# Second expert bias carried in the per-block weight row and added by the Vector engine during PSUM evacuation; expert table assembled directly in DRAM

A Trainium2 kernel in raw Bass, reviewed for correctness before it was run.

## The reference

~~~python
import numpy as np
import jax
import jax.numpy as jnp
def _softmax(x, axis=-1):
    return jax.nn.softmax(x, axis=axis)
def _gelu(x):
    return jax.nn.gelu(x, approximate=True)
def _silu(x):
    return jax.nn.silu(x)
def _sigmoid(x):
    return jax.nn.sigmoid(x)
def _layernorm(x, axis=-1, eps=1e-05):
    m = jnp.mean(x, axis=axis, keepdims=True)
    v = jnp.var(x, axis=axis, keepdims=True)
    return (x - m) / jnp.sqrt(v + eps)
def _scatter_add(tgt, idx, src, axis=0):
    return tgt.at[idx].add(src)
def _segment_sum(src, seg, n):
    return jax.ops.segment_sum(src, seg, n)
kernel_name = 'mk_macaron_d1_jaxref_r8_0ead74'
def setup_inputs(seed: int=0):
    np.random.seed(seed)
    _w = jnp.asarray
    def _L0_attn_setup():
        import jax, jax.numpy as jnp
        import numpy as np
        D_MODEL = 128
        EXPAND = 2
        D_STATE = 128
        D_CONV = 4
        HEADDIM = 64
        CHUNK = 64
        D_INNER = EXPAND * D_MODEL
        NHEADS = D_INNER // HEADDIM
        CONV_DIM = D_INNER + 2 * D_STATE
        D_IN_PROJ = 2 * D_INNER + 2 * D_STATE + NHEADS
        EPS = 1e-05
        def _segsum(a):
            T = a.shape[-1]
            cs = jnp.cumsum(a, -1)
            ss = cs[..., :, None] - cs[..., None, :]
            mask = jnp.tril(jnp.ones((T, T), dtype=bool))
            return jnp.where(mask, ss, -jnp.inf)
        def _ssd(xdt, A, Bm, Cm):
            b, l, h, p = xdt.shape
            c = l // CHUNK
            xr = xdt.reshape(b, c, CHUNK, h, p)
            Ar = A.reshape(b, c, CHUNK, h).transpose(0, 3, 1, 2)
            Br = Bm.reshape(b, c, CHUNK, -1)
            Cr = Cm.reshape(b, c, CHUNK, -1)
            Acs = jnp.cumsum(Ar, -1)
            Lmat = jnp.exp(_segsum(Ar))
            Y_diag = jnp.einsum('bcln,bcsn,bhcls,bcshp->bclhp', Cr, Br, Lmat, xr)
            decay_states = jnp.exp(Acs[..., -1:] - Acs)
            states = jnp.einsum('bcln,bhcl,bclhp->bchpn', Br, decay_states, xr)
            A_last = jnp.pad(Acs[..., -1], ((0, 0), (0, 0), (1, 0)))
            decay_chunk = jnp.exp(_segsum(A_last))
            states = jnp.concatenate([jnp.zeros_like(states[:, :1]), states], axis=1)
            new_states = jnp.einsum('bhzc,bchpn->bzhpn', decay_chunk, states)
            prev = new_states[:, :-1]
            Y_off = jnp.einsum('bcln,bchpn,bhcl->bclhp', Cr, prev, jnp.exp(Acs))
            return (Y_diag + Y_off).reshape(b, l, h, p)
        key = jax.random.key(seed)
        ks = jax.random.split(key, 8)
        B, L = (4, 256)
        x = jax.random.normal(ks[0], (B, L, D_MODEL), dtype=jnp.float32)
        W_in = jax.random.normal(ks[1], (D_IN_PROJ, D_MODEL), dtype=jnp.float32) * 0.02
        conv_w = jax.random.normal(ks[2], (CONV_DIM, D_CONV), dtype=jnp.float32) * 0.2
        conv_b = jax.random.normal(ks[3], (CONV_DIM,), dtype=jnp.float32) * 0.02
        dt = jax.random.uniform(ks[4], (NHEADS,), minval=0.001, maxval=0.1)
        dt_bias = (dt + jnp.log(-jnp.expm1(-dt))).astype(jnp.float32)
        A_log = jnp.log(jax.random.uniform(ks[5], (NHEADS,), minval=1.0, maxval=16.0)).astype(jnp.float32)
        Dskip = jnp.ones((NHEADS,), dtype=jnp.float32)
        norm_w = jnp.ones((D_INNER,), dtype=jnp.float32)
        W_out = jax.random.normal(ks[6], (D_MODEL, D_INNER), dtype=jnp.float32) * 0.02
        ln_g = jnp.ones((D_MODEL,), dtype=jnp.float32)
        ln_b = jnp.zeros((D_MODEL,), dtype=jnp.float32)
        return {'x': x, 'W_in': W_in, 'conv_w': conv_w, 'conv_b': conv_b, 'dt_bias': dt_bias, 'A_log': A_log, 'Dskip': Dskip, 'norm_w': norm_w, 'W_out': W_out, 'ln_g': ln_g, 'ln_b': ln_b}
    _L0_attn_in = _L0_attn_setup()
    def _L0_ffn_setup():
        import jax, jax.numpy as jnp
        import numpy as np
        HIDDEN = 128
        NUM_EXPERTS = 8
        TOP_K = 2
        B, S = (4, 128)
        key = jax.random.key(seed)
        ks = jax.random.split(key, 8)
        H, E = (HIDDEN, NUM_EXPERTS)
        sc = lambda fan_in: 1.0 / np.sqrt(fan_in)
        x = jax.random.normal(ks[0], (B, S, H), dtype=jnp.float32)
        Wr = jax.random.uniform(ks[1], (H, E), minval=-sc(H), maxval=sc(H), dtype=jnp.float32)
        br = jax.random.uniform(ks[2], (E,), minval=-sc(H), maxval=sc(H), dtype=jnp.float32)
        W1 = jax.random.uniform(ks[3], (E, H, 2 * H), minval=-sc(H), maxval=sc(H), dtype=jnp.float32)
        b1 = jax.random.uniform(ks[4], (E, 2 * H), minval=-sc(H), maxval=sc(H), dtype=jnp.float32)
        W2 = jax.random.uniform(ks[5], (E, 2 * H, H), minval=-sc(2 * H), maxval=sc(2 * H), dtype=jnp.float32)
        b2 = jax.random.uniform(ks[6], (E, H), minval=-sc(2 * H), maxval=sc(2 * H), dtype=jnp.float32)
        return {'x': x, 'Wr': Wr, 'br': br, 'W1': W1, 'b1': b1, 'W2': W2, 'b2': b2}
    _L0_ffn_in = _L0_ffn_setup()
    _d = {'L0_attn_x': _L0_attn_in['x'], 'L0_attn_W_in': _L0_attn_in['W_in'], 'L0_attn_conv_w': _L0_attn_in['conv_w'], 'L0_attn_conv_b': _L0_attn_in['conv_b'], 'L0_attn_dt_bias': _L0_attn_in['dt_bias'], 'L0_attn_A_log': _L0_attn_in['A_log'], 'L0_attn_Dskip': _L0_attn_in['Dskip'], 'L0_attn_norm_w': _L0_attn_in['norm_w'], 'L0_attn_W_out': _L0_attn_in['W_out'], 'L0_attn_ln_g': _L0_attn_in['ln_g'], 'L0_attn_ln_b': _L0_attn_in['ln_b'], 'L0_ffn_Wr': _L0_ffn_in['Wr'], 'L0_ffn_br': _L0_ffn_in['br'], 'L0_ffn_W1': _L0_ffn_in['W1'], 'L0_ffn_b1': _L0_ffn_in['b1'], 'L0_ffn_W2': _L0_ffn_in['W2'], 'L0_ffn_b2': _L0_ffn_in['b2']}
    _x0 = _d['L0_attn_x']
    _d['L0_attn_x'] = jax.random.normal(jax.random.fold_in(jax.random.key(seed), 1), (32, 256, 128), dtype=_x0.dtype)
    del _x0
    return _d
def reference(L0_attn_x, L0_attn_W_in, L0_attn_conv_w, L0_attn_conv_b, L0_attn_dt_bias, L0_attn_A_log, L0_attn_Dskip, L0_attn_norm_w, L0_attn_W_out, L0_attn_ln_g, L0_attn_ln_b, L0_ffn_Wr, L0_ffn_br, L0_ffn_W1, L0_ffn_b1, L0_ffn_W2, L0_ffn_b2):
    def _L0_attn_ref(x, W_in, conv_w, conv_b, dt_bias, A_log, Dskip, norm_w, W_out, ln_g, ln_b):
        import jax, jax.numpy as jnp
        import numpy as np
        D_MODEL = 128
        EXPAND = 2
        D_STATE = 128
        D_CONV = 4
        HEADDIM = 64
        CHUNK = 64
        D_INNER = EXPAND * D_MODEL
        NHEADS = D_INNER // HEADDIM
        CONV_DIM = D_INNER + 2 * D_STATE
        D_IN_PROJ = 2 * D_INNER + 2 * D_STATE + NHEADS
        EPS = 1e-05
        def _segsum(a):
            T = a.shape[-1]
            cs = jnp.cumsum(a, -1)
            ss = cs[..., :, None] - cs[..., None, :]
            mask = jnp.tril(jnp.ones((T, T), dtype=bool))
            return jnp.where(mask, ss, -jnp.inf)
        def _ssd(xdt, A, Bm, Cm):
            b, l, h, p = xdt.shape
            c = l // CHUNK
            xr = xdt.reshape(b, c, CHUNK, h, p)
            Ar = A.reshape(b, c, CHUNK, h).transpose(0, 3, 1, 2)
            Br = Bm.reshape(b, c, CHUNK, -1)
            Cr = Cm.reshape(b, c, CHUNK, -1)
            Acs = jnp.cumsum(Ar, -1)
            Lmat = jnp.exp(_segsum(Ar))
            Y_diag = jnp.einsum('bcln,bcsn,bhcls,bcshp->bclhp', Cr, Br, Lmat, xr)
            decay_states = jnp.exp(Acs[..., -1:] - Acs)
            states = jnp.einsum('bcln,bhcl,bclhp->bchpn', Br, decay_states, xr)
            A_last = jnp.pad(Acs[..., -1], ((0, 0), (0, 0), (1, 0)))
            decay_chunk = jnp.exp(_segsum(A_last))
            states = jnp.concatenate([jnp.zeros_like(states[:, :1]), states], axis=1)
            new_states = jnp.einsum('bhzc,bchpn->bzhpn', decay_chunk, states)
            prev = new_states[:, :-1]
            Y_off = jnp.einsum('bcln,bchpn,bhcl->bclhp', Cr, prev, jnp.exp(Acs))
            return (Y_diag + Y_off).reshape(b, l, h, p)
        B, L, _ = x.shape
        mu = jnp.mean(x, -1, keepdims=True)
        var = jnp.mean((x - mu) ** 2, -1, keepdims=True)
        xn = (x - mu) * jax.lax.rsqrt(var + EPS) * ln_g + ln_b
        zxbcdt = xn @ W_in.T
        z = zxbcdt[..., :D_INNER]
        xBC = zxbcdt[..., D_INNER:D_INNER + CONV_DIM]
        dt_raw = zxbcdt[..., D_INNER + CONV_DIM:]
        xp = jnp.pad(xBC, ((0, 0), (D_CONV - 1, 0), (0, 0)))
        conv = conv_b + sum((xp[:, k:k + L, :] * conv_w[:, k] for k in range(D_CONV)))
        xBC = jax.nn.silu(conv)
        xs = xBC[..., :D_INNER]
        Bm = xBC[..., D_INNER:D_INNER + D_STATE]
        Cm = xBC[..., D_INNER + D_STATE:]
        dt = jax.nn.softplus(dt_raw + dt_bias)
        A = -jnp.exp(A_log)
        xh = xs.reshape(B, L, NHEADS, HEADDIM)
        y = _ssd(xh * dt[..., None], dt * A, Bm, Cm)
        y = y + Dskip[None, None, :, None] * xh
        y = y.reshape(B, L, D_INNER)
        y = y * jax.nn.silu(z)
        y = y * jax.lax.rsqrt(jnp.mean(y * y, -1, keepdims=True) + EPS) * norm_w
        y = y @ W_out.T
        return y + x
    def _L0_ffn_ref(x, Wr, br, W1, b1, W2, b2):
        import jax, jax.numpy as jnp
        import numpy as np
        HIDDEN = 128
        NUM_EXPERTS = 8
        TOP_K = 2
        B, S = (4, 128)
        B_, S_, H = x.shape
        xf = x.reshape(-1, H)
        logits = xf @ Wr + br
        topk_w, topk_idx = jax.lax.top_k(logits, TOP_K)
        topk_w = jax.nn.softmax(topk_w, axis=-1)
        gate = jnp.sum(jax.nn.one_hot(topk_idx, NUM_EXPERTS, dtype=xf.dtype) * topk_w[..., None], axis=1)
        h = jax.nn.relu(jnp.einsum('th,ehf->etf', xf, W1) + b1[:, None, :])
        y = jnp.einsum('etf,efh->eth', h, W2) + b2[:, None, :]
        out = jnp.einsum('te,eth->th', gate, y)
        return out.reshape(B_, S_, H)
    x = L0_attn_x
    x = x + 0.5 * _L0_ffn_ref(_layernorm(x, axis=-1), L0_ffn_Wr, L0_ffn_br, L0_ffn_W1, L0_ffn_b1, L0_ffn_W2, L0_ffn_b2)
    x = x + _L0_attn_ref(_layernorm(x, axis=-1), L0_attn_W_in, L0_attn_conv_w, L0_attn_conv_b, L0_attn_dt_bias, L0_attn_A_log, L0_attn_Dskip, L0_attn_norm_w, L0_attn_W_out, L0_attn_ln_g, L0_attn_ln_b)
    x = x + 0.5 * _L0_ffn_ref(_layernorm(x, axis=-1), L0_ffn_Wr, L0_ffn_br, L0_ffn_W1, L0_ffn_b1, L0_ffn_W2, L0_ffn_b2)
    return x
_drawn_inputs = setup_inputs
def setup_inputs(seed=0):
    import zlib
    import numpy as np
    out = dict(_drawn_inputs(seed))
    spreads = {'L0_attn_Dskip': (1.0, 0.2),
     'L0_attn_norm_w': (1.0, 0.577),
     'L0_attn_ln_g': (1.0, 0.2),
     'L0_attn_ln_b': (0.0, 0.386)}
    factors = {'L0_attn_dt_bias': 8.0, 'L0_attn_A_log': 8.0, 'L0_ffn_b1': 5.118, 'L0_ffn_b2': 2.844}
    for name, (base, spread) in spreads.items():
        noise = np.random.default_rng([zlib.crc32(name.encode()), seed]).standard_normal(out[name].shape)
        drawn = base * np.exp(spread * noise) if base else spread * noise
        out[name] = jnp.asarray(drawn.astype(out[name].dtype))
    for name, factor in factors.items():
        out[name] = (out[name] * factor).astype(out[name].dtype)
    return out
~~~

## The kernel before

This version passed the check below.

Parts that the change does not touch are left out, as marked.

~~~python
from contextlib import ExitStack
from itertools import chain
import concourse.bass as bass
from concourse import mybir
ALU = mybir.AluOpType
ACT = mybir.ActivationFunctionType
AX = mybir.AxisListType
F32 = mybir.dt.float32
BF16 = mybir.dt.bfloat16
I32 = mybir.dt.int32
ENGINE = mybir.EngineType
P = 128
D = 128
D_INNER = 256
NHEADS = 4
HEADDIM = D_INNER // NHEADS
NSTATE = 128
D_CONV = 4
NEXP = 8
FF = 256
EPS = 1e-5
SEQ = 256
CH = SEQ // P
BW = 4
TW = BW * CH
ROWS_BOUND = (2 * TW * P + NEXP * (P - 1)) // P
GROUP = 4
IN_FLIGHT = 3
RING = GROUP * IN_FLIGHT
NB = -(-ROWS_BOUND // RING) * RING
GROUPS = NB // GROUP
ROUNDS = NB // RING
ZCOL, XCOL, DTCOL = 0, D_INNER, 2 * D_INNER + 2 * NSTATE
NPROJ = DTCOL + NHEADS
MAGIC = 0x5F3759DF
HUGE = 3.0e38
# ... lines 37 to 62 left out
RSQRT_STEPS = 12
DISPATCH_STEPS = 2 * TW + 1 + RSQRT_STEPS + 30
MIX0_STEPS = 3 * TW + 2 * RSQRT_STEPS + 17
SCAN_STEPS = 2 * BW + 1 + RSQRT_STEPS
COMBINE_STEPS = TW
def build_program(nc, x, w_in_t, conv_w, conv_b, dt_bias, a_log, dskip, norm_w, w_out_t,
                  ln_g, ln_b, wr, br, w1, b1, w2, b2, out):
    n_seq = x.shape[0]
    NT = n_seq * SEQ // P
    NW = NT // TW
    assert NT == NW * TW and NW > 4
    x_rows = x.rearrange("b (c p) d -> p (b c) d", p=P)
    out_rows = out.rearrange("b (c p) d -> p (b c) d", p=P)
    sorted_in = [nc.dram_tensor(f"sorted_in{p}", [NB * P, D], F32, kind="Internal").ap() for p in range(2)]
    sorted_out = [nc.dram_tensor(f"sorted_out{p}", [NB * P, D], F32, kind="Internal").ap() for p in range(2)]
    w1_dram = nc.dram_tensor("w1_dram", [NEXP, P, FF + 2], F32, kind="Internal").ap()
    cs_dram = nc.dram_tensor("cs_rows", [CH * BW * NHEADS, P], F32, kind="Internal").ap()
    with ExitStack() as ctx:
        def sb(name, shape, dt=F32):
            return ctx.enter_context(nc.sbuf_tensor(name, shape, dt))
        def sem(name):
            return ctx.enter_context(nc.semaphore(name))
        ident = sb("ident", [P, P])
        upper = sb("upper", [P, P])
        below_bf = sb("below_bf", [P, P], BF16)
        ones = sb("ones", [P, P])
        ones_bf = sb("ones_bf", [P, P], BF16)
        causal = sb("causal", [P, 3, P])
        expert_rev = sb("expert_rev", [P, TW, NEXP])
# ... lines 92 to 96 left out
        w_out_sb = sb("w_out_sb", [P, 2, D])
        conv_w_sb = sb("conv_w_sb", [P, 4, D_CONV])
        conv_b_sb = sb("conv_b_sb", [P, 4])
        dtb_sb = sb("dtb_sb", [P, NHEADS])
        aneg_sb = sb("aneg_sb", [P, NHEADS])
        dskip_sb = sb("dskip_sb", [P, 2])
        normw_sb = sb("normw_sb", [P, 2])
        lng_sb = sb("lng_sb", [P, 1])
        lnb_sb = sb("lnb_sb", [P, 1])
        wr_pad = sb("wr_pad", [P, 64])
        br_sb = sb("br_sb", [P, NEXP])
        w2_sb = sb("w2_sb", [P, 2 * NEXP, D])
        b2_part = [sb(f"b2_part{i}", [1, NEXP * D], BF16) for i in range(3)]
        b2_parts = sb("b2_parts", [3, NEXP, D], BF16)
        X = sb("X", [P, NT, D])
        stats = sb("stats", [P, TW, 6])
        mv = sb("mv", [P, TW, 2])
        rs_v = sb("rs_v", [P, TW])
        rs_i = sb("rs_i", [P, TW], I32)
        rs_h = sb("rs_h", [P, TW])
        rs_t = sb("rs_t", [P, TW])
        rs_y = sb("rs_y", [P, TW], I32)
        mix_stats = sb("mix_stats", [P, TW, 6])
        mix_mv = sb("mix_mv", [P, TW, 2])
        mix_v = sb("mix_v", [P, TW])
        mix_i = sb("mix_i", [P, TW], I32)
# ... lines 123 to 141 left out
        rank = sb("rank", [P, NEXP, TW])
        cmp = sb("cmp", [P, NEXP, TW])
        nblk = sb("nblk", [P, NEXP])
        bend = sb("bend", [P, NEXP])
        bstart = sb("bstart", [P, NEXP])
        bcmp = sb("bcmp", [1, NB, NEXP])
        bsum = sb("bsum", [1, NB])
        pos = sb("pos", [P, 2, TW])
        idx = sb("idx", [P, 2, 2, TW], I32)
        gate = sb("gate", [P, 2, 2, TW])
        block_expert = sb("block_expert", [1, 2, NB], I32)
        xb = sb("xb", [P, RING, D])
        w1b = sb("w1b", [P, RING, FF + 2])
        xbT = sb("xbT", [P, 2, P])
        hb = sb("hb", [P, 2, 2, P])
        yb = sb("yb", [P, RING, D])
        yg = sb("yg", [P, 2, TW, D])
        un = sb("un", [P, TW, D])
        unT = sb("unT", [P, TW * P])
        r1 = sb("r1", [P, TW])
        dtx = sb("dtx", [P, CH, BW, NHEADS])
        dta = sb("dta", [P, CH, BW, NHEADS])
        dte = sb("dte", [P, CH, BW, NHEADS])
        dtu = sb("dtu", [P, CH, BW, NHEADS])
        dtl = sb("dtl", [P, CH, BW, NHEADS])
        dtr = sb("dtr", [P, CH, BW, NHEADS])
        dt_t = sb("dt_t", [P, CH, BW, NHEADS])
        a_t = sb("a_t", [P, CH, BW, NHEADS])
        cs_t = sb("cs_t", [P, CH * BW * NHEADS])
        ncs_t = sb("ncs_t", [P, CH, BW, NHEADS])
        cs_r = sb("cs_r", [CH * BW * NHEADS, P])
        csb = sb("csb", [P, CH, BW * NHEADS, P])
        acc = sb("acc", [P, 3, 2 * SEQ])
        xbc = sb("xbc", [P, 4, BW * SEQ])
        zs = sb("zs", [P, 2, BW * SEQ])
        xdt = sb("xdt", [P, 2, CH, NHEADS, HEADDIM])
        gm = sb("gm", [P, 2, 3, P])
        decay = sb("decay", [P, 2, 3 * NHEADS * P])
        w1_whole = decay[:].rearrange("p j a -> p (j a)")[:, 0:NEXP * (FF + 2)].rearrange("p (e f) -> p e f", e=NEXP)
        w1_rows, w1_bias = w1_whole[:, :, 0:FF], w1_whole[:, :, FF:FF + 2]
        b2_row, b2_rest = (zs[0:1, i, 0:NEXP * D] for i in range(2))
        yz = sb("yz", [P, 2, 2, SEQ])
        sq = sb("sq", [P, 2, 2, SEQ])
        o_sb = sb("o_sb", [P, BW, 2 * D + 2 * 64])
        bank = [ctx.enter_context(nc.psum_tensor(f"bank{i}", [P, 512], F32)) for i in range(8)]
        def per_slot(name):
            return [sem(f"{name}_slot{p}") for p in range(2)]
        def per_group(name):
            return [[sem(f"{name}_slot{p}_group{s}") for s in range(IN_FLIGHT)] for p in range(2)]
        router_loaded = sem("router_loaded")
        weights_loaded = sem("weights_loaded")
        pool_consts = sem("pool_consts")
        pool_fill = sem("pool_fill")
        sorted_zeroed = per_slot("sorted_zeroed")
        fixed_dve = sem("fixed_dve")
        fixed_act = sem("fixed_act")
        b2_split = sem("b2_split")
        w1_stored = sem("w1_stored")
        b2_ready = sem("b2_ready")
        sp_past = sem("sp_past")
        pool_past = sem("pool_past")
        dve_past = sem("dve_past")
        x_loaded = sem("x_loaded")
        d_chain = per_slot("d_chain")
        d_xn = per_slot("d_xn")
        d_T = per_slot("d_T")
        d_xT = per_slot("d_xT")
        d_logits = per_slot("d_logits")
        d_margin = per_slot("d_margin")
        d_exp = per_slot("d_exp")
        d_chosen = per_slot("d_chosen")
# ... lines 213 to 222 left out
        e_Y = per_slot("e_Y")
        e_y = per_slot("e_y")
        gathered = per_slot("gathered")
        c_chain = per_slot("c_chain")
# ... lines 227 to 252 left out
        b_T = sem("b_T")
        b_G = sem("b_G")
        b_xdt = sem("b_xdt")
        b_gm = sem("b_gm")
        b_decay = sem("b_decay")
        b_mix = sem("b_mix")
        b_Y = sem("b_Y")
        b_yz = sem("b_yz")
        b_sq = sem("b_sq")
        b_O = sem("b_O")
        b_o = sem("b_o")
        b_x = sem("b_x")
        WEIGHT_DMAS = 15
        POOL_CONSTS = 10
        def router_ready(eng):
            eng.wait_ge(router_loaded, 16 * 2)
            eng.wait_ge(pool_consts, POOL_CONSTS)
        def consts_ready(eng):
            eng.wait_ge(weights_loaded, 16 * WEIGHT_DMAS)
            eng.wait_ge(pool_consts, POOL_CONSTS)
            eng.wait_ge(fixed_dve, 3)
            eng.wait_ge(fixed_act, 1)
        def step_past(eng, marker):
            eng.sem_inc(marker, 1)
        def expert_of(eng, p, b):
            return nc.values_load(block_expert[0:1, p, b:b + 1], engines=[eng], min_val=0, max_val=NEXP - 1,
                                  skip_runtime_bounds_check_because="the routing's minimum keeps it in 0 to NEXP - 1")
        T_BANKS, H_BANKS, Y_BANKS = ((0,), (0, 1)), (2, 3), ((4,), (4, 5))
        PROJECT_BANKS = (1, 5, 7)
        PROJECT_TILES = [("xBC", i, q) for q in range(2) for i in range(4)] + [("z", m, q) for q in range(2) for m in range(2)]
# ... lines 283 to 286 left out
        LOOP_FROM, LOOP_TO = 2, NW - 2
# ... lines 288 to 299 left out
                step(k)
            with eng.Fori(LOOP_FROM, LOOP_TO) as k:
                step(k)
            for k in range(LOOP_TO, NW - 1):
                step(k)
            last_steps()
        block = ctx.enter_context(nc.Block())
        @block.sync
        def _(sp):
            def load_x(v):
                sp.dma_start(X[:, bass.ds(v * TW, TW), :], x_rows[:, bass.ds(v * TW, TW), :]).then_inc(x_loaded, 16)
            load_x(0)
            sp.wait_ge(pool_fill, 1)
            sp.dma_start(wr_pad[:, 0:NEXP], wr).then_inc(router_loaded, 16)
            sp.dma_start(br_sb[:], br.partition_broadcast(P)).then_inc(router_loaded, 16)
            loads = [
                (w1_rows, w1.rearrange("e h f -> h e f")), (w1_bias, b1),
                (b2_row, b2.rearrange("e d -> (e d)").unsqueeze(0)),
                (lng_sb[:], ln_g), (lnb_sb[:], ln_b),
                (dtb_sb[:], dt_bias.partition_broadcast(P)), (aneg_sb[:], a_log.partition_broadcast(P)),
                (conv_w_sb[:], conv_w), (conv_b_sb[:], conv_b), (normw_sb[:], norm_w),
                (w2_sb[:], w2.rearrange("e (m p) n -> p (e m) n", p=P)),
                (w_in_sb[:], w_in_t), (w_out_sb[:], w_out_t.rearrange("(m p) n -> p m n", p=P)),
                *((dskip_sb[64 * g:64 * g + 64, :], dskip[g].partition_broadcast(64)) for g in range(2)),
            ]
            assert len(loads) == WEIGHT_DMAS
            for dst, src in loads:
                sp.dma_start(dst, src).then_inc(weights_loaded, 16)
            sp.wait_ge(pool_fill, 2)
            zero = yg[:].rearrange("p k i d -> p (k i) d")
            for p in (1, 0):
                rows = sorted_in[p].rearrange("(k p) d -> p k d", p=P)
                for a in range(0, NB, 2 * TW):
                    k = min(2 * TW, NB - a)
                    sp.dma_start(rows[:, a:a + k, :], zero[:, 0:k, :]).then_inc(sorted_zeroed[p], 16)
            sp.wait_ge(weights_loaded, 16 * WEIGHT_DMAS)
            sp.dma_start(w1_dram.rearrange("e h f -> h e f"), w1_whole).then_inc(w1_stored, 16)
            load_x(1)
            sp.wait_ge(w1_stored, 16)
            sp.wait_ge(b2_split, 5)
            for i in range(3):
                sp.dma_start(b2_parts[i:i + 1].rearrange("p e d -> p (e d)"), b2_part[i][:]).then_inc(b2_ready, 16)
            def wait_sp(semaphore, value):
                wait_past(sp, semaphore, value)
                step_past(sp, sp_past)
            def experts_of(p, g):
                return [expert_of(ENGINE.SP, p, GROUP * g + a) for a in range(GROUP)]
            def rows_of(dram, g):
                return dram[g * GROUP * P:(g + 1) * GROUP * P, :].rearrange("(a p) d -> p a d", p=P)
            def load(p, g, experts):
                s = g % IN_FLIGHT
                sp.dma_start(xb[:, GROUP * s:GROUP * s + GROUP, :], rows_of(sorted_in[p], g)).then_inc(xb_loaded[p][s], 16)
                for a, e in enumerate(experts):
                    sp.dma_start(w1b[:, GROUP * s + a, :], w1_dram[bass.ds(e, 1)].rearrange("a h f -> (a h) f")).then_inc(w1_loaded[p][s], 16)
            def store(v, p, g):
                s = g % IN_FLIGHT
                wait_sp(e_y[p], v * NB + GROUP * (g + 1))
                sp.dma_start(rows_of(sorted_out[p], g), yb[:, GROUP * s:GROUP * s + GROUP, :]).then_inc(y_stored[p][s], 16)
            def sources_ready(v, p):
                wait_sp(d_plan[p], v + 1)
# ... lines 360 to 364 left out
            def store_decays(w):
                wait_sp(cs_loaded, 16 * w)
                wait_sp(m_csr, w + 1)
                sp.dma_start(cs_dram, cs_r[:]).then_inc(cs_stored, 16)
            def spread_decays(w):
                wait_sp(cs_stored, 16 * (w + 1))
                sp.dma_start(csb[:].rearrange("p c k l -> p (c k l)"),
                             cs_dram.rearrange("r l -> (r l)").partition_broadcast(P)).then_inc(cs_loaded, 16)
            def store_out(w, p, combines):
                wait_sp(c_x[p], TW * combines)
                sp.dma_start(out_rows[:, bass.ds(w * TW, TW), :],
                             X[:, bass.ds(w * TW, TW), :]).then_inc(out_stored, 16)
            def experts(v, p, next_v, w=None):
                if w is not None:
# ... lines 379 to 429 left out
            store_out(NW - 1, 0, NW)
            sp.wait_ge(out_stored, 16 * NW)
        @block.gpsimd
        def _(pool):
# ... lines 434 to 436 left out
            pool.memset(ones[:], 1.0).then_inc(pool_consts, 1)
            pool.memset(ones_bf[:], 1.0).then_inc(pool_consts, 1)
            pool.memset(causal[:, 1, :], 1.0).then_inc(pool_consts, 1)
            pool.wait_ge(pool_consts, 4)
# ... lines 441 to 470 left out
            def gather(v, p, other):
# ... lines 472 to 476 left out
                for k in range(2):
                    for i in range(TW):
                        pool.indirect_dma_start(
                            out=yg[:, k, i, :], out_offset=None, in_=sorted_out[p],
                            in_offset=bass.IndirectOffsetOnAxis(ap=idx[:, p, k, i:i + 1], axis=0)).then_inc(gathered[p], 16)
            def step(k):
                if has(k - 2):
# ... lines 484 to 503 left out
        def _(act):
# ... lines 505 to 616 left out
            def first_steps():
                finish(route(0, 1))
                act.wait_ge(weights_loaded, 16 * WEIGHT_DMAS)
                act.activation(aneg_sb[:], aneg_sb[:], ACT.Exp).then_inc(fixed_act, 1)
                consts_ready(act)
# ... lines 622 to 627 left out
            ROUTE_AT = (11, 13, 22)
            PROJECT_AT = (1, 3) + tuple(range(5, 23))
            PREPARE_AT = (1, 15, 17, 19, 20, 22)
# ... lines 631 to 639 left out
        def _(pe):
# ... lines 641 to 645 left out
            def route(v, p, used):
# ... lines 647 to 663 left out
                pe.matmul(bank[6][:, 0:64], below_bf[:], by_expert, start=True, stop=True)
                pe.matmul(bank[6][:, 64:128], ones_bf[:], by_expert, start=True, stop=True).then_inc(d_rank[p], 1)
                yield
            def prepare(v, used):
# ... lines 668 to 677 left out
                for i in range(TW):
                    mm = pe.matmul(bank[7][:, 64 * i:64 * i + 64], unT[:, P * i:P * i + P],
                                   w_in_sb[:, NPROJ - 64:NPROJ], start=True, stop=True)
                mm.then_inc(m_dt, 1)
                yield
                pe.wait_ge(m_a, v + 1)
                half = BW * NHEADS
                a_rows = a_t[:].rearrange("p c j h -> p (c j h)")
                pe.matmul(bank[6][:, 0:2 * half], upper[:], a_rows, start=True, stop=False)
                pe.matmul(bank[6][:, half:2 * half], ones[:], a_rows[:, 0:half], start=False,
                          stop=True).then_inc(m_cs, 1)
                yield
                pe.wait_ge(m_cst, v + 1)
                pe.transpose(bank[7][0:2 * half, 0:P], cs_t[:], ident[:]).then_inc(m_csT, 1)
            def banks_free(done):
                for q in range(2):
                    wait_past(pe, e_y[q], NB * done[q])
                wait_past(pe, b_o, BW * done[2])
            def experts(v, p, done, side, at, second=iter(()), second_at=()):
                t_banks, y_banks = T_BANKS[p], Y_BANKS[p]
                pe.wait_ge(d_plan[p], v + 1)
                def turn_x(b):
                    if b % GROUP == 0:
                        pe.wait_ge(xb_loaded[p][b % RING // GROUP], 16 * (ROUNDS * v + b // RING + 1))
                    if b >= len(t_banks):
                        pe.wait_ge(e_xT[p], v * NB + b + 1 - len(t_banks))
                    pe.transpose(bank[t_banks[b % len(t_banks)]][:, 0:P], xb[:, b % RING, :], ident[:]).then_inc(e_T[p], 1)
                def up(b):
                    if b % GROUP == 0:
                        pe.wait_ge(w1_loaded[p][b % RING // GROUP], 16 * GROUP * (ROUNDS * v + b // RING + 1))
                    pe.wait_ge(e_xT[p], v * NB + b + 1)
                    if b >= 2:
                        pe.wait_ge(e_h[p], v * NB + b - 1)
                    for f in range(2):
                        mm = pe.matmul(bank[H_BANKS[b % 2]][:, P * f:P * f + P], w1b[:, b % RING, P * f:P * f + P],
                                       xbT[:, b % 2, :], start=True, stop=True)
                        if f == 0:
                            numbers[b % 2] = expert_of(ENGINE.PE, p, b)
                    mm.then_inc(e_H[p], 1)
                def down(b):
                    e = numbers[b % 2]
                    pe.wait_ge(e_h[p], v * NB + b + 1)
                    if b == 0:
                        banks_free(done)
                    if b >= len(y_banks):
                        pe.wait_ge(e_y[p], v * NB + b + 1 - len(y_banks))
                    y = bank[y_banks[b % len(y_banks)]][:, 0:P]
                    pe.matmul(y, ones_bf[0:3, :],
                              b2_parts[:, bass.ds(e, 1), :].rearrange("p a d -> p (a d)"), start=True, stop=False)
                    for f in range(2):
                        mm = pe.matmul(y, hb[:, b % 2, f, :],
                                       w2_sb[:, bass.ds(2 * e + f, 1), :].rearrange("p a d -> p (a d)"),
                                       start=False, stop=(f == 1))
                    mm.then_inc(e_Y[p], 1)
                numbers = [None, None]
                turn_x(0)
                turn_x(1)
                up(0)
                for b in range(NB):
                    if b + 2 < NB:
                        turn_x(b + 2)
                    if b >= 1:
                        down(b - 1)
                    if b + 1 < NB:
                        up(b + 1)
# ... lines 743 to 747 left out
            def project(w, done):
                banks_free(done)
                pe.wait_ge(m_csr, w + 1)
                for n, (what, i, q) in enumerate(PROJECT_TILES):
# ... lines 752 to 756 left out
                    pe.matmul(bank[PROJECT_BANKS[n % 3]][:], w_in_sb[:, first + P * i:first + P * i + P],
                              unT[:, 512 * q:512 * q + 512], start=True, stop=True).then_inc(ready, 1)
                    yield
            def mixer(w, done, side):
                def sources(j):
# ... lines 762 to 769 left out
                    t = SEQ * j
                    pe.matmul(bank[1][:, 0:SEQ], xbc[:, 2, t:t + P], xbc[:, 3, t:t + SEQ], start=True, stop=True)
                    pe.matmul(bank[1][:, SEQ:SEQ + P], xbc[:, 2, t + P:t + SEQ], xbc[:, 3, t + P:t + SEQ],
                              start=True, stop=True).then_inc(b_G, 1)
                def outputs(j):
                    pe.wait_ge(b_mix, 2 * (BW * w + j + 1))
                    wait_past(pe, b_yz, BW * w + j - 1)
                    first, second = decay_view(decay[:, j % 2, :])
                    for h in range(NHEADS):
                        a = HEADDIM * (h % 2)
                        o = bank[2 + j % 2][a:a + HEADDIM, SEQ * (h // 2):SEQ * (h // 2) + SEQ]
                        pe.matmul(o, xdt[:, j % 2, 0, h, :], first[:, h, :], start=True, stop=False)
                        mm = pe.matmul(o[:, P:SEQ], xdt[:, j % 2, 1, h, :], second[:, h, :], start=False, stop=True)
                    mm.then_inc(b_Y, 1)
                def project_out(j):
# ... lines 785 to 812 left out
                        advance(side)
            def step(k):
                experts(k, 0, (k, k, k), route(k, 1, (k + 1, k, k + 1)), ROUTE_AT, project(k, (k, k, k)), PROJECT_AT)
                side = route(k + 1, 0, (k + 1, k + 1, k + 1)) if has(k + 2) else iter(())
                mixer(k, (k + 1, k, k), side)
                finish(side)
                routed = k + 2 if has(k + 2) else k + 1
                experts(k, 1, (k + 1, k, k + 1), prepare(k + 1, (routed, k + 1, k + 1)), PREPARE_AT)
            def first_steps():
                router_ready(pe)
                finish(route(0, 1, (0, 0, 0)))
                consts_ready(pe)
                pe.wait_ge(b2_ready, 16 * 3)
                experts(0, 1, (0, 0, 0), route(0, 0, (0, 1, 0)), (3, 4, 5, 6))
                experts(0, 0, (0, 1, 0), route(1, 0, (1, 1, 0)), (3, 4, 5, 6))
                finish(prepare(0, (1, 1, 0)))
                finish(project(0, (1, 1, 0)))
                mixer(0, (1, 1, 0), iter(()))
                finish(prepare(1, (2, 1, 1)))
            ROUTE_AT = (10, 12, 14, 19)
            PROJECT_AT = (0, 2, 4, 6, 8, 10, 12, 14, 16, 18, 20, 21)
            PREPARE_AT = (15, 16, 18, 21, 22)
            def last_steps():
                k = NW - 1
                finish(project(k, (k, k, k)))
# ... lines 838 to 843 left out
        def _(dve):
            def rsqrt(ch, bufs):
                v, i, h, t, yi = (b[:] for b in bufs)
                y = yi.bitcast(F32)
                yield from ch.link(dve.tensor_scalar(i, v.bitcast(I32), 1, None, ALU.logical_shift_right))
                yield from ch.link(dve.tensor_scalar(yi, i, -1.0, float(MAGIC), ALU.mult, ALU.add))
                yield from ch.link(dve.tensor_scalar(h, v, -0.5, None, ALU.mult))
                for _ in range(3):
                    yield from ch.link(dve.tensor_tensor(t, y, y, ALU.mult))
                    yield from ch.link(dve.tensor_tensor(t, t, h, ALU.mult))
                    yield from ch.link(dve.scalar_tensor_tensor(y, t, 1.5, y, ALU.add, ALU.mult))
            rs = (rs_v, rs_i, rs_h, rs_t, rs_y)
            prep = (mix_v, mix_i, mix_h, mix_t, mix_y)
            fin = (fin_v, fin_i, fin_h, fin_t, fin_y)
            def x_tile(w, i):
                return X[:, bass.ds(w * TW + i, 1), :].rearrange("p a d -> p (a d)")
            def moments(ch, w, stats, mv, var_eps):
                for i in range(TW):
# ... lines 862 to 868 left out
                ch.settle()
                yield from ch.link(dve.tensor_scalar(var_eps[:], mv[:, :, 1], EPS, None, ALU.add))
            def over_experts(a):
                return a.unsqueeze(2).broadcast_to([P, TW, NEXP])
            def route(v, p, other):
                w = served(v, p)
# ... lines 875 to 883 left out
                for i in range(TW):
                    dve.tensor_scalar(xn[:, p, i, :], x_tile(w, i), mv_[:, i, 0:1], y[:, i:i + 1],
                                      ALU.subtract, ALU.mult).then_inc(d_xn[p], 1)
                    yield
                dve.wait_ge(d_logits[p], v + 1)
# ... lines 889 to 892 left out
                for k in range(2):
# ... lines 894 to 899 left out
                    if k == 0:
                        yield from ch.link(dve.scalar_tensor_tensor(lg2[:], oh[:, 0], -HUGE, lg[:], ALU.mult, ALU.add))
                        src = lg2
                dve.tensor_tensor(chosen[:], oh[:, 0], oh[:, 1], ALU.add).then_inc(d_chosen[p], 1)
                dve.tensor_tensor(dm[:], mx[:, 2, :], mx[:, 0, :], ALU.subtract).then_inc(d_margin[p], 1)
                yield
                def places():
# ... lines 907 to 944 left out
            def combine(v, p):
# ... lines 946 to 953 left out
                for i in range(TW):
                    dve.scalar_tensor_tensor(x_tile(w, i), yg[:, 1, i, :], gate[:, p, 1, i:i + 1],
                                             x_tile(w, i), ALU.mult, ALU.add).then_inc(c_x[p], 1)
                    yield
                dve.wait_ge(c_x[p], TW * (v + 1))
                step_past(dve, dve_past)
                assert ch.k == COMBINE_STEPS
            def prepare(v):
# ... lines 962 to 968 left out
                yield from ch.link(dve.tensor_tensor(mix_v[:], mix_t[:], mix_mv[:, :, 1], ALU.mult))
                yield from ch.link(dve.tensor_scalar(mix_v[:], mix_v[:], EPS, None, ALU.add))
                yield from rsqrt(ch, prep)
                yield from ch.link(dve.tensor_tensor(mix_h[:], r1[:], y, ALU.mult))
                for i in range(TW):
                    dve.tensor_scalar(un[:, i, :], x_tile(v, i), mix_mv[:, i, 0:1], mix_h[:, i:i + 1],
                                      ALU.subtract, ALU.mult).then_inc(m_u, 1)
                    yield
                yield from ch.link(dve.scalar_tensor_tensor(mix_t[:], mix_mv[:, :, 0], -1.0, r1[:], ALU.mult, ALU.mult))
                yield from ch.link(dve.tensor_scalar(mix_v[:], r1[:], 1.0, None, ALU.add))
                dve.wait_ge(m_u, TW * (v + 1))
                for i in range(TW):
                    ch.mark(dve.tensor_scalar(x_tile(v, i), x_tile(v, i), mix_v[:, i:i + 1], mix_t[:, i:i + 1],
                                              ALU.mult, ALU.add))
                    yield
                dve.wait_ge(m_dt, v + 1)
                raw = bank[7][:].rearrange("p (j c f) -> p c j f", j=BW, c=CH)[:, :, :, 64 - NHEADS:64]
                for c in range(CH):
                    ch.mark(dve.tensor_tensor(dtx[:, c], raw[:, c], dtb_sb[:].unsqueeze(1).broadcast_to([P, BW, NHEADS]),
                                              ALU.add))
                yield
                ch.settle()
                dve.scalar_tensor_tensor(dta[:], dtx[:], -1.0, dtx[:], ALU.mult, ALU.max).then_inc(m_abs, 1)
                yield
                dve.wait_ge(m_exp, v + 1)
                dve.tensor_scalar(dtu[:], dte[:], 1.0, None, ALU.add).then_inc(m_one, 1)
                yield
                dve.wait_ge(m_one, v + 1)
                ch.mark(dve.reciprocal(dtr[:], dtu[:]))
                yield from ch.link(dve.tensor_scalar(dta[:], dtu[:], -1.0, None, ALU.add))
                yield from ch.link(dve.scalar_tensor_tensor(dta[:], dta[:], -1.0, dte[:], ALU.mult, ALU.add))
                yield from ch.link(dve.tensor_tensor(dta[:], dta[:], dtr[:], ALU.mult))
                dve.wait_ge(m_log, v + 1)
                yield from ch.link(dve.tensor_tensor(dta[:], dta[:], dtl[:], ALU.add))
                yield from ch.link(dve.scalar_tensor_tensor(dt_t[:], dtx[:], 0.0, dta[:], ALU.max, ALU.add))
                dve.tensor_tensor(a_t[:].rearrange("p c j h -> p (c j) h"), dt_t[:].rearrange("p c j h -> p (c j) h"),
                                  aneg_sb[:].unsqueeze(1).broadcast_to([P, CH * BW, NHEADS]), ALU.mult).then_inc(m_a, 1)
                yield
                dve.wait_ge(m_cs, v + 1)
                wait_past(dve, b_decay, 8 * BW * v)
                sums = bank[6][:, 0:CH * BW * NHEADS]
                dve.tensor_copy(cs_t[:], sums).then_inc(m_cst, 1)
                yield from ch.link(dve.tensor_scalar(ncs_t[:].rearrange("p c j h -> p (c j h)"), sums, -1.0, None,
                                                     ALU.mult))
                step_past(dve, dve_past)
                assert ch.k == MIX0_STEPS, ch.k
            def prepare_weights():
                dve.wait_ge(weights_loaded, 16 * WEIGHT_DMAS)
                dve.wait_ge(fixed_act, 1)
                dve.tensor_scalar(aneg_sb[:], aneg_sb[:], -1.0, None, ALU.mult).then_inc(fixed_dve, 1)
                for m in range(2):
                    dve.tensor_scalar(w_out_sb[:, m, :], w_out_sb[:, m, :], normw_sb[:, m:m + 1], None,
                                      ALU.mult).then_inc(fixed_dve, 1)
                rest = b2_row
                for i in range(3):
                    if i:
                        dve.wait_ge(b2_split, 2 * i - 1)
                        dve.tensor_tensor(b2_rest, rest, b2_part[i - 1][:], ALU.subtract).then_inc(b2_split, 1)
                        dve.wait_ge(b2_split, 2 * i)
                        rest = b2_rest
                    dve.tensor_copy(b2_part[i][:], rest).then_inc(b2_split, 1)
                consts_ready(dve)
            def experts(v, p, done, sides):
                y_banks = Y_BANKS[p]
                def rows(b):
                    dve.wait_ge(e_Y[p], v * NB + b + 1)
                    s = b % RING
                    if b % GROUP == 0 and b >= RING:
                        dve.wait_ge(y_stored[p][s // GROUP], 16 * (ROUNDS * v + b // RING))
                    elif b % GROUP == 0:
                        for q in range(2):
                            wait_past(dve, y_stored[q][s // GROUP], 16 * ROUNDS * done[q])
                    dve.tensor_copy(yb[:, s, :], bank[y_banks[b % len(y_banks)]][:, 0:P]).then_inc(e_y[p], 1)
                for b in range(NB):
                    if b > 0:
                        rows(b)
                    for n in range(max(rate[b] for _, rate in sides)):
                        for side, rate in sides:
                            if n < rate[b]:
                                advance(side)
                    if b == 0:
                        rows(b)
            def convolve(w):
                for q in range(2):
                    for i in range(4):
# ... lines 1054 to 1057 left out
                        for back in range(1, D_CONV):
                            if back > 1:
                                dve.wait_ge(p_older, 16 * w + 2 * k + back - 1)
                            ins = dve.scalar_tensor_tensor(
                                a[:, :, back:], v[:, :, :SEQ - back], conv_w_sb[:, i, D_CONV - 1 - back:D_CONV - back],
                                a[:, :, back:], ALU.mult, ALU.add)
                            ins.then_inc(p_older if back < D_CONV - 1 else p_tap, 1)
                            yield
            def mixer(w, side):
                def weights(j):
                    dve.wait_ge(b_T, BW * w + j + 1)
                    wait_past(dve, b_Y, BW * w + j - 1)
                    dve.tensor_tensor(xdt[:, j % 2], bank[0][:].rearrange("p (c h d) -> p c h d", c=CH, h=NHEADS),
                                      dt_t[:, :, j, :].unsqueeze(3).broadcast_to([P, CH, NHEADS, HEADDIM]),
                                      ALU.mult).then_inc(b_xdt, 1)
                    dve.wait_ge(b_G, BW * w + j + 1)
# ... lines 1074 to 1077 left out
                    dve.wait_ge(b_decay, 8 * (BW * w + j + 1))
                    mixing = decay_view(decay[:, j % 2, :])
                    g = gm[:, j % 2].rearrange("p a l -> p (a l)")
                    for part, cols in ((0, slice(0, SEQ)), (1, slice(SEQ, 3 * P))):
                        n = cols.stop - cols.start
                        dve.scalar_tensor_tensor(mixing[part], mixing[part], 1.0,
                                                 g[:, cols].unsqueeze(1).broadcast_to([P, NHEADS, n]),
                                                 ALU.min, ALU.mult).then_inc(b_mix, 1)
                    advance(side, WEIGHTS_SIDE[j][1])
                def gated(j):
                    dve.wait_ge(b_Y, BW * w + j + 1)
                    wait_past(dve, b_O, BW * w + j - 1)
                    for m in range(2):
                        t = slice(SEQ * j, SEQ * j + SEQ)
                        ch.mark(dve.scalar_tensor_tensor(yz[:, j % 2, m, :], xbc[:, m, t], dskip_sb[:, m:m + 1],
                                                         bank[2 + j % 2][:, SEQ * m:SEQ * m + SEQ], ALU.mult, ALU.add))
                    advance(side, GATED_SIDE[j][0])
                    ch.settle()
# ... lines 1096 to 1106 left out
            def last_norm(w):
# ... lines 1108 to 1114 left out
                for i in range(TW):
                    dve.scalar_tensor_tensor(x_tile(w, i), o_sb[:, i // CH, D * (i % CH):D * (i % CH) + D],
                                             y[:, i:i + 1], x_tile(w, i), ALU.mult, ALU.add).then_inc(b_x, 1)
                    yield
                dve.wait_ge(b_x, TW * (w + 1))
# ... lines 1120 to 1156 left out
            NORM, CHOICE = 2 * TW + 1 + RSQRT_STEPS + TW, 13 + 14
            WEIGHTS_SIDE = ((0, 0), (2, 4), (1, 2), (2, 2))
            GATED_SIDE = ((2, 2), (0, 0), (2, 2), (2, 4))
            assert sum(map(sum, WEIGHTS_SIDE + GATED_SIDE)) == CHOICE
            ROUTE_RATE = [6, 6, 4, 4, 3, 3, 3, 3, 3, 2, 0, 0, 0, 0, 3, 3, 4, 3, 0] + [6] * (NB - 19)
            TAP_RATE = [0, 0] + [2, 1] * 8 + [0] * (NB - 18)
            NORM_RATE = [0] * 10 + [4, 4, 4, 3, 3, 3, 3, 3, 3, 3, 2, 2] + [0] * (NB - 22)
            assert sum(NORM_RATE) == NORM
            PREPARE_RATE = [5] * 4 + [11, 11, 12, 8, 8, 8, 9, 9] + [4] * 6 + [5] * (NB - 18)
# ... lines 1166 to 1182 left out
def kernel(**inputs):
# ... lines 1184 to 1201 left out
    args = {n: nc.dram_tensor(f"in_{n}", v.shape, mybir.dt.from_np(v.dtype), kind="ExternalInput").ap()
            for n, v in arrays.items()}
    out = nc.dram_tensor("out", a["attn_x"].shape, F32, kind="ExternalOutput").ap()
# ... lines 1205 to 1208 left out
~~~

## The change

Each expert's second bias used to enter through a K=3 bf16 matmul on three split parts, which cost preparation work, two semaphores and one extra matmul per block. The change widens each row of `w1_dram` and `w1b` by D columns holding `b2` repeated on every partition, so the bias arrives with the block's first-layer weights. The Vector engine's copy of the result out of PSUM becomes an add of that bias. The table is now built by three DRAM-to-DRAM transfers at the start, so it no longer borrows `decay` and `zs` as staging.

~~~diff
--- before.py
+++ after.py
@@ -74,9 +74,9 @@
     x_rows = x.rearrange("b (c p) d -> p (b c) d", p=P)
     out_rows = out.rearrange("b (c p) d -> p (b c) d", p=P)
     sorted_in = [nc.dram_tensor(f"sorted_in{p}", [NB * P, D], F32, kind="Internal").ap() for p in range(2)]
     sorted_out = [nc.dram_tensor(f"sorted_out{p}", [NB * P, D], F32, kind="Internal").ap() for p in range(2)]
-    w1_dram = nc.dram_tensor("w1_dram", [NEXP, P, FF + 2], F32, kind="Internal").ap()
+    w1_dram = nc.dram_tensor("w1_dram", [NEXP, P, FF + 2 + D], F32, kind="Internal").ap()
     cs_dram = nc.dram_tensor("cs_rows", [CH * BW * NHEADS, P], F32, kind="Internal").ap()
     with ExitStack() as ctx:
         def sb(name, shape, dt=F32):
             return ctx.enter_context(nc.sbuf_tensor(name, shape, dt))
@@ -105,10 +105,8 @@
         lnb_sb = sb("lnb_sb", [P, 1])
         wr_pad = sb("wr_pad", [P, 64])
         br_sb = sb("br_sb", [P, NEXP])
         w2_sb = sb("w2_sb", [P, 2 * NEXP, D])
-        b2_part = [sb(f"b2_part{i}", [1, NEXP * D], BF16) for i in range(3)]
-        b2_parts = sb("b2_parts", [3, NEXP, D], BF16)
         X = sb("X", [P, NT, D])
         stats = sb("stats", [P, TW, 6])
         mv = sb("mv", [P, TW, 2])
         rs_v = sb("rs_v", [P, TW])
@@ -150,9 +148,9 @@
         idx = sb("idx", [P, 2, 2, TW], I32)
         gate = sb("gate", [P, 2, 2, TW])
         block_expert = sb("block_expert", [1, 2, NB], I32)
         xb = sb("xb", [P, RING, D])
-        w1b = sb("w1b", [P, RING, FF + 2])
+        w1b = sb("w1b", [P, RING, FF + 2 + D])
         xbT = sb("xbT", [P, 2, P])
         hb = sb("hb", [P, 2, 2, P])
         yb = sb("yb", [P, RING, D])
         yg = sb("yg", [P, 2, TW, D])
@@ -176,11 +174,8 @@
         zs = sb("zs", [P, 2, BW * SEQ])
         xdt = sb("xdt", [P, 2, CH, NHEADS, HEADDIM])
         gm = sb("gm", [P, 2, 3, P])
         decay = sb("decay", [P, 2, 3 * NHEADS * P])
-        w1_whole = decay[:].rearrange("p j a -> p (j a)")[:, 0:NEXP * (FF + 2)].rearrange("p (e f) -> p e f", e=NEXP)
-        w1_rows, w1_bias = w1_whole[:, :, 0:FF], w1_whole[:, :, FF:FF + 2]
-        b2_row, b2_rest = (zs[0:1, i, 0:NEXP * D] for i in range(2))
         yz = sb("yz", [P, 2, 2, SEQ])
         sq = sb("sq", [P, 2, 2, SEQ])
         o_sb = sb("o_sb", [P, BW, 2 * D + 2 * 64])
         bank = [ctx.enter_context(nc.psum_tensor(f"bank{i}", [P, 512], F32)) for i in range(8)]
@@ -194,11 +189,9 @@
         pool_fill = sem("pool_fill")
         sorted_zeroed = per_slot("sorted_zeroed")
         fixed_dve = sem("fixed_dve")
         fixed_act = sem("fixed_act")
-        b2_split = sem("b2_split")
         w1_stored = sem("w1_stored")
-        b2_ready = sem("b2_ready")
         sp_past = sem("sp_past")
         pool_past = sem("pool_past")
         dve_past = sem("dve_past")
         x_loaded = sem("x_loaded")
@@ -261,9 +254,9 @@
         b_sq = sem("b_sq")
         b_O = sem("b_O")
         b_o = sem("b_o")
         b_x = sem("b_x")
-        WEIGHT_DMAS = 15
+        WEIGHT_DMAS = 12
         POOL_CONSTS = 10
         def router_ready(eng):
             eng.wait_ge(router_loaded, 16 * 2)
             eng.wait_ge(pool_consts, POOL_CONSTS)
@@ -308,14 +301,15 @@
         def _(sp):
             def load_x(v):
                 sp.dma_start(X[:, bass.ds(v * TW, TW), :], x_rows[:, bass.ds(v * TW, TW), :]).then_inc(x_loaded, 16)
             load_x(0)
+            sp.dma_start(w1_dram[:, :, 0:FF].rearrange("e h f -> h e f"), w1.rearrange("e h f -> h e f")).then_inc(w1_stored, 16)
+            sp.dma_start(w1_dram[:, :, FF:FF + 2].rearrange("e h f -> h e f"), b1).then_inc(w1_stored, 16)
+            sp.dma_start(w1_dram[:, :, FF + 2:].rearrange("e h f -> h e f"), b2.partition_broadcast(P)).then_inc(w1_stored, 16)
             sp.wait_ge(pool_fill, 1)
             sp.dma_start(wr_pad[:, 0:NEXP], wr).then_inc(router_loaded, 16)
             sp.dma_start(br_sb[:], br.partition_broadcast(P)).then_inc(router_loaded, 16)
             loads = [
-                (w1_rows, w1.rearrange("e h f -> h e f")), (w1_bias, b1),
-                (b2_row, b2.rearrange("e d -> (e d)").unsqueeze(0)),
                 (lng_sb[:], ln_g), (lnb_sb[:], ln_b),
                 (dtb_sb[:], dt_bias.partition_broadcast(P)), (aneg_sb[:], a_log.partition_broadcast(P)),
                 (conv_w_sb[:], conv_w), (conv_b_sb[:], conv_b), (normw_sb[:], norm_w),
                 (w2_sb[:], w2.rearrange("e (m p) n -> p (e m) n", p=P)),
@@ -331,15 +325,10 @@
                 rows = sorted_in[p].rearrange("(k p) d -> p k d", p=P)
                 for a in range(0, NB, 2 * TW):
                     k = min(2 * TW, NB - a)
                     sp.dma_start(rows[:, a:a + k, :], zero[:, 0:k, :]).then_inc(sorted_zeroed[p], 16)
-            sp.wait_ge(weights_loaded, 16 * WEIGHT_DMAS)
-            sp.dma_start(w1_dram.rearrange("e h f -> h e f"), w1_whole).then_inc(w1_stored, 16)
             load_x(1)
-            sp.wait_ge(w1_stored, 16)
-            sp.wait_ge(b2_split, 5)
-            for i in range(3):
-                sp.dma_start(b2_parts[i:i + 1].rearrange("p e d -> p (e d)"), b2_part[i][:]).then_inc(b2_ready, 16)
+            sp.wait_ge(w1_stored, 16 * 3)
             def wait_sp(semaphore, value):
                 wait_past(sp, semaphore, value)
                 step_past(sp, sp_past)
             def experts_of(p, g):
@@ -721,14 +710,12 @@
                         banks_free(done)
                     if b >= len(y_banks):
                         pe.wait_ge(e_y[p], v * NB + b + 1 - len(y_banks))
                     y = bank[y_banks[b % len(y_banks)]][:, 0:P]
-                    pe.matmul(y, ones_bf[0:3, :],
-                              b2_parts[:, bass.ds(e, 1), :].rearrange("p a d -> p (a d)"), start=True, stop=False)
                     for f in range(2):
                         mm = pe.matmul(y, hb[:, b % 2, f, :],
                                        w2_sb[:, bass.ds(2 * e + f, 1), :].rearrange("p a d -> p (a d)"),
-                                       start=False, stop=(f == 1))
+                                       start=(f == 0), stop=(f == 1))
                     mm.then_inc(e_Y[p], 1)
                 numbers = [None, None]
                 turn_x(0)
                 turn_x(1)
@@ -821,9 +808,8 @@
             def first_steps():
                 router_ready(pe)
                 finish(route(0, 1, (0, 0, 0)))
                 consts_ready(pe)
-                pe.wait_ge(b2_ready, 16 * 3)
                 experts(0, 1, (0, 0, 0), route(0, 0, (0, 1, 0)), (3, 4, 5, 6))
                 experts(0, 0, (0, 1, 0), route(1, 0, (1, 1, 0)), (3, 4, 5, 6))
                 finish(prepare(0, (1, 1, 0)))
                 finish(project(0, (1, 1, 0)))
@@ -1018,16 +1004,8 @@
                 dve.tensor_scalar(aneg_sb[:], aneg_sb[:], -1.0, None, ALU.mult).then_inc(fixed_dve, 1)
                 for m in range(2):
                     dve.tensor_scalar(w_out_sb[:, m, :], w_out_sb[:, m, :], normw_sb[:, m:m + 1], None,
                                       ALU.mult).then_inc(fixed_dve, 1)
-                rest = b2_row
-                for i in range(3):
-                    if i:
-                        dve.wait_ge(b2_split, 2 * i - 1)
-                        dve.tensor_tensor(b2_rest, rest, b2_part[i - 1][:], ALU.subtract).then_inc(b2_split, 1)
-                        dve.wait_ge(b2_split, 2 * i)
-                        rest = b2_rest
-                    dve.tensor_copy(b2_part[i][:], rest).then_inc(b2_split, 1)
                 consts_ready(dve)
             def experts(v, p, done, sides):
                 y_banks = Y_BANKS[p]
                 def rows(b):
@@ -1037,9 +1015,10 @@
                         dve.wait_ge(y_stored[p][s // GROUP], 16 * (ROUNDS * v + b // RING))
                     elif b % GROUP == 0:
                         for q in range(2):
                             wait_past(dve, y_stored[q][s // GROUP], 16 * ROUNDS * done[q])
-                    dve.tensor_copy(yb[:, s, :], bank[y_banks[b % len(y_banks)]][:, 0:P]).then_inc(e_y[p], 1)
+                    dve.tensor_tensor(yb[:, s, :], bank[y_banks[b % len(y_banks)]][:, 0:P], w1b[:, s, FF + 2:],
+                                      ALU.add).then_inc(e_y[p], 1)
                 for b in range(NB):
                     if b > 0:
                         rows(b)
                     for n in range(max(rate[b] for _, rate in sides)):
~~~

## The check

The check is the build for the chip, then a run in the instruction-level simulator with its race detector on. The run must end, and the outputs must be finite and agree with the reference within bounds. The ways it can end:

A. it passes
B. a data race: two accesses to the same memory (SBUF, PSUM or DRAM) that nothing orders, a PSUM bank conflict among them
C. a semaphore race: a wait that different increments can meet, or an increment or clear that is not ordered with a wait and can change what the wait sees
D. deadlock or hang: instructions wait on each other for ever, whether the build finds the cycle, the simulator stops, or the run times out
E. NaN or inf turns up in an output or on the way
F. wrong values: finite, but they differ from the reference by more than the check allows
G. a read of memory that was never written or still holds another tile's data, or an access out of bounds
H. the build refuses the kernel: no space, an operand or instruction that the hardware rules do not allow, or a check of the builder such as low-precision accumulation
I. the chip stops the program with an error

## The review, before the run

**Reuse of `w1b` (least trusted).** The Vector engine is a new and later reader: `dve.tensor_tensor(yb[:, s, :], ..., w1b[:, s, FF + 2:], ALU.add)`. A reload of the slot must now wait for `e_y`; before, the up-projection and the activation that reads the bias columns were enough.
- The loop that issues reloads is not shown.
- `load(p, g, experts)` takes no `v` and holds no wait. `store` begins with `wait_sp(e_y[p], v * NB + GROUP * (g + 1))`.
- The likely order is therefore store group g, then load group g+3 into the same four slots. With NB=24, RING=12 and GROUPS=6, that wait covers exactly the four Vector reads of the group.
- If the hidden loop instead reloads on `e_h`, the result is a race.

**Read after write on `w1b`.** PE waits `w1_loaded` at each group's first `up`, and `down(b)` follows `up(b)` in PE order. `e_Y` increments on the last matmul of `down`, and the Vector engine waits `e_Y >= v*NB+b+1`. The chain is complete.

**Slot match.** The load writes `GROUP*(g%3)+a`, which equals `b % 12` for b = 4g+a. The bias therefore belongs to the same expert that `down` uses for `w2_sb`.

**Table in DRAM.**
- Columns 0:256, 256:258 and 258:386 tile the 386-wide row, so nothing is left unwritten.
- The three writes are unordered but disjoint in bytes. The old `w1_rows` and `w1_bias` loads interleaved the same way in SBUF and passed.
- The shapes agree: [128,8,256], [128,8,2] and [128,8,128]. `b2` is [8,128], and `partition_broadcast(P)` should prepend a zero step. Its other visible uses look one-dimensional, a small build risk.
- Each transfer is about 1024 runs over 16 engines, far from descriptor limits.

**`w1_stored`.** Three increments of 16 meet one wait at 48, with no visible wait at a partial value. SP issues every `w1b` load after it.

**`weights_loaded`.** Two `lng`/`lnb`, two `dtb`/`aneg`, three `conv_w`/`conv_b`/`normw`, `w2`, `w_in`, `w_out` and two `dskip` make 12, matching `WEIGHT_DMAS = 12`; an assert checks it. Visible waits use the constant.

**`x_loaded`.** `load_x(1)` no longer sits behind the `weights_loaded` wait, so it can be in flight with `load_x(0)` on one semaphore. The Trainium skill's DMA page warns that a partial count can be filled by a later transfer. The old code also had no explicit wait on `x_loaded` between the two, so the formal order under this check is probably unchanged. This is the second doubt.

**Removed semaphores.** `b2_split` and `b2_ready` disappear with all their visible increments and waits. The staging they protected in `zs` is gone, and `decay` no longer needs to outlive the table store. No new cycle arises, because SP now waits on less.

**PSUM.** `start=(f == 0)`, `stop=(f == 1)` opens and closes one group per block. PE still waits `e_y` before reusing a Y bank, and the evacuating add carries that increment. The skill's PSUM page allows one PSUM tensor input per Vector instruction; here there is one PSUM input and one SBUF input, all fp32 [128,128].

**Layout and numerics.** The second matmul puts tokens on partitions and D on columns. The bias varies along columns and repeats on partitions, so the add is right. Full fp32 `b2` replaces the three-part sum and is no less accurate.

**Space.** `w1b` grows by 12·128·4 = 6144 bytes per partition. The removed tiles free 3·2048 + 2048 = 8192, so SBUF use falls by 2 KiB.

**Zeroing.** `yg` is still filled before its reads (`pool_fill` 2). The `sorted_zeroed` increments are unchanged.

Chances: A 73%, B 9%, C 7%, D 1%, E 1%, F 2%, G 2%, H 4%, I 1%.

Forecast: A.

## The result

The version failed with a semaphore race.

~~~text
SemaphoreRace: SP (I-76) increments semaphore 112:x_loaded from 16 to 32 and is not ordered after DVE (I-14696)'s wait for it >= 16, which can be met by SP (I-52) (incremented it to 16) and also by this update: on hardware the wait may pass after either.
~~~

## The repair

A later version passed the same check. Against the failing version:

~~~diff
--- before.py
+++ after.py
@@ -320,18 +320,19 @@
             for dst, src in loads:
                 sp.dma_start(dst, src).then_inc(weights_loaded, 16)
             sp.wait_ge(pool_fill, 2)
             zero = yg[:].rearrange("p k i d -> p (k i) d")
             for p in (1, 0):
                 rows = sorted_in[p].rearrange("(k p) d -> p k d", p=P)
                 for a in range(0, NB, 2 * TW):
                     k = min(2 * TW, NB - a)
                     sp.dma_start(rows[:, a:a + k, :], zero[:, 0:k, :]).then_inc(sorted_zeroed[p], 16)
+            sp.wait_ge(d_xn[1], 1)
             load_x(1)
             sp.wait_ge(w1_stored, 16 * 3)
             def wait_sp(semaphore, value):
                 wait_past(sp, semaphore, value)
                 step_past(sp, sp_past)
             def experts_of(p, g):
                 return [expert_of(ENGINE.SP, p, GROUP * g + a) for a in range(GROUP)]
             def rows_of(dram, g):
                 return dram[g * GROUP * P:(g + 1) * GROUP * P, :].rearrange("(a p) d -> p a d", p=P)
~~~

## Why

**The fault.** Two DMAs share the semaphore `x_loaded`, and after the change nothing orders the second against a wait meant for the first. `load_x` ends in `.then_inc(x_loaded, 16)`, so `load_x(0)` takes the semaphore to 16 and `load_x(1)` takes it to 32. DVE waits for at least 16 before it uses the first window; that wait stands in lines left out, but the message quotes it.

**Which instructions these are.** The new SP code can be counted from `load_x(0)`, taken as I-52:
- three `w1_stored` DMAs are 53 to 55;
- `wait_ge(pool_fill, 1)` is 56;
- the two router loads are 57 and 58;
- the twelve `loads` are 59 to 70;
- `wait_ge(pool_fill, 2)` is 71;
- the zeroing is 72 to 75. NB is 24 and the step `2 * TW` is 16, which gives two DMAs per slot.

`load_x(1)` is then 76, the I-76 of the message.

**What went missing.** The only waits left between the two loads are on `pool_fill`. By its name it is raised by Pool for its fills; its increments stand in lines left out. Neither wait shows that `load_x(0)` has landed or that DVE has passed its wait.

The old code had `sp.wait_ge(weights_loaded, 16 * WEIGHT_DMAS)` and the table store just before `load_x(1)`. The wait was there for the staged table, which the change removed, and it went with the table. It had a second effect. By the Trainium skill's page "DMA: Bandwidth & Descriptors", a semaphore increment is a strongly ordered write that lands after every earlier write of that DMA engine. A weight load over 128 partitions, such as `w2_sb`, uses all 16 engines. So a full `weights_loaded` implies that all 16 increments of `load_x(0)` had landed, and `x_loaded` already stood at 16 when `load_x(1)` was issued.

**The repair.** The one added line is `sp.wait_ge(d_xn[1], 1)` before `load_x(1)`. `d_xn[1]` is raised by DVE's `dve.tensor_scalar(xn[:, p, i, :], x_tile(w, i), ...)` in `route`. The first route in the other engines' `first_steps` is `route(0, 1)`, and DVE's first increment must come after its own wait for that window. SP therefore issues the second load only after the wait has passed, and only I-52 can have met it. This is a real cure: it adds the missing edge from DVE to SP and does more than the old wait did. It also delays `load_x(1)`, and everything behind it on SP, until the first normalised tile; the time cost was not measured.

**What has nothing to do with it.** The repaired version keeps the wider `w1b`, the DRAM-to-DRAM table build, the DVE add of the bias, the new `start=(f == 0)` and the removal of `b2_split` and `b2_ready`. It passed, so none of these fails this check. The old `sp.wait_ge(b2_split, 5)` stood after `load_x(1)` and could not order it.

**Not settled.** The printed old code shows no edge from DVE's wait to `load_x(1)` either, yet it passed. Either the detector accepts it when the first update is known to be complete, or simulated timing played a part. A left-out line is no likely source of an edge: SP's lines between the two loads are all printed, the `pool_fill` waits stand in both versions, and the 15 increments of `weights_loaded` are SP's own loads. Putting the `weights_loaded` wait back before `load_x(1)`, instead of the repair, was not run.

## On a chip

Yes, it could: the skill's DMA page reports on trn2 that, with two DMAs in flight on one semaphore, early engine completions of the later one can fill the count and leave partitions stale for the reader. Here one engine would have to finish its share of `load_x(1)` while another still lacked its share of `load_x(0)`, with about twenty DMAs queued between them, so it is possible but unlikely, and no chip run is shown.

## The review in hindsight

The review found the place, quoted the right warning and still dismissed it. The step that went wrong is "The old code also had no explicit wait on `x_loaded` between the two, so the formal order under this check is probably unchanged." It assumed that only a wait on `x_loaded` itself could order the two loads. Its own previous sentence but one had said that `load_x(1)` "no longer sits behind the `weights_loaded` wait".

Listing SP's waits between the two loads would have shown the change. Before, there was a full count over 15 DMAs issued after `load_x(0)`, which shows the first load complete. After, there are two `pool_fill` waits, which say nothing of either load or of DVE. With updates to 16 and to 32 against a wait for 16, the second update can then meet the wait.

The remark that "SP now waits on less" was used only to rule out a deadlock; the same fact was the reason to raise the chance of a race. C got 7 percent.

The first doubt, the reload of `w1b`, was reasonable given the lines left out. The repaired version passed with that part untouched.

## What to carry to other kernels

When a change deletes a wait, list everything it ordered, not only the buffer it was written for; here a wait for staged weights also kept two loads on one semaphore apart. For each semaphore that successive DMAs share and that some wait meets at a partial value, short of their total, check that the later DMA is issued only after its issuer knows the earlier one complete or the consumer of the earlier count has passed its wait, or give each in-flight buffer its own semaphore. In the repair that order came from a wait on something the consumer signals after its own wait, `d_xn[1]`; check it for the right count and for every engine that waits on the shared semaphore.
